# A change to a kernel

A Trainium2 kernel in raw Bass for eight cores. Each change is traced through the code before it is run; then its result is given, and at the end why.

## The inputs

From the reference program:

~~~python
kernel_name = 'mk_seq_postln_d1_jaxref_2048_0b6d9c'
~~~

The reference program's inputs, by name, type and shape, before any split over the cores:

~~~text
L0_attn_x: float32 [4, 2048, 2048]
L0_attn_w_q: float32 [2048, 2048]
L0_attn_w_k: float32 [2048, 2048]
L0_attn_w_v: float32 [2048, 2048]
L0_attn_w_o: float32 [2048, 2048]
L0_attn_gate: float32 [1]
L0_attn_memories: float32 [4, 2048, 2048]
L0_attn_memory_norms: float32 [4, 2048]
L0_ffn_w_up: float32 [4096, 2048]
L0_ffn_w_down: float32 [2048, 4096]
~~~

## The kernel

This version passes the check below. Parts that the changes do not touch are left out, as marked.

~~~python
import math
import numpy as np
import ml_dtypes
from contextlib import ExitStack
import concourse.bass as bass
import concourse.mybir as mybir
from concourse.bass_utils import run_bass_kernel_spmd
F32 = mybir.dt.float32
BF16 = mybir.dt.bfloat16
F8 = mybir.dt.float8e4
ALU = mybir.AluOpType
AX = mybir.AxisListType
AF = mybir.ActivationFunctionType
BF = ml_dtypes.bfloat16
D = 2048
S = 2048
M4 = 4
DI = 4096
NCK = 16
NCI = 32
OWN = 1024
CH = 512
ATT_SCALE = float(128) ** -0.5
LN_EPS = 1e-5
MAGIC = 12582912.0
ATT_EPS = 1e-6
Q_EPS = 1e-5
NB8 = 8
QUNITS = ([(oc, 0) for oc in range(4)] + [(oc, 1) for oc in range(4)]
          + [(oc, lc) for oc in range(4, NCK) for lc in (0, 1)]
          + [(oc, lc) for oc in range(NCK) for lc in (2, 3)])
NQ = len(QUNITS)
NPAIR = 8
NSTEP = 16 * NPAIR
MAG_Q, MAG_KV = 48, 14
SUM_STEP, THR_STEP, PIECE_STEP, LAST_PAIR = 45, 47, 50, 112
FIRST_MEM = {123: [0], 124: [1], 125: [2], 126: [3], 127: [4], 128: [5], 129: [6, 7]}
def beside(step):
    p, t = divmod(step, 16)
    if step >= NSTEP or (t >= 8 and p == NPAIR - 1):
        return [("m", 0, ss) for ss in FIRST_MEM.get(step, [])]
    return [("v", p, t), ("v", p, 8 + t)] if t < 8 else [("k", p + 1, t - 8)]
def cell_order():
    cells = [("k", 0, n) for n in range(8)]
    for step in range(NSTEP + 2):
        cells += beside(step)
        if step % 2 and step >= 3:
            cells.append(("o", (step - 3) // 2, 0))
        if step in (SUM_STEP, THR_STEP):
            cells.append(("w", step, 0))
    return {c: i for i, c in enumerate(cells)}
CELL = cell_order()
NA, NP = 30, 64
def build_program():
    nc = bass.Bass("TRN2", target_bir_lowering=False)
    dt = nc.dram_tensor
    xB = dt("xB", [4 * 128, NCK * CH], F32, kind="ExternalInput")
    x_own = dt("x_own", [OWN, D], F32, kind="ExternalInput")
    wqB = dt("wqB", [NCK * 128, NCK * 128], F32, kind="ExternalInput")
    wkB = dt("wkB", [8 * 128, NCK * 256], F32, kind="ExternalInput")
    wvB = dt("wvB", [8 * 128, NCK * 256], F32, kind="ExternalInput")
    woB = dt("woB", [4 * 128, NCK * CH], F32, kind="ExternalInput")
    memB = dt("memB", [16 * 128, NCK * CH], F32, kind="ExternalInput")
    mnB = dt("mnB", [128, NCK * M4], F32, kind="ExternalInput")
    wupB = dt("wupB", [8 * 128, NCK * CH], F32, kind="ExternalInput")
    wdnB = dt("wdnB", [4 * 128, NCI * CH], F32, kind="ExternalInput")
    gate = dt("gate", [1, 1], F32, kind="ExternalInput")
    maskc = dt("maskc", [128, 256], BF16, kind="ExternalInput")
    identb = dt("identb", [128, 128], BF16, kind="ExternalInput")
    ident4 = dt("ident4", [4, 4], F32, kind="ExternalInput")
    onesrf = dt("onesrf", [1, 128], F32, kind="ExternalInput")
    onescf = dt("onescf", [128, 1], F32, kind="ExternalInput")
    out = dt("out", [OWN, D], F32, kind="ExternalOutput")
    wup8 = dt("wup8", [8 * 128, NCK * CH], F8, kind="Internal")
    wdn8 = dt("wdn8", [4 * 128, NCI * CH], F8, kind="Internal")
    x2d = dt("x2d", [OWN, D], F32, kind="Internal")
    sigd = dt("sigd", [NCK * 128, OWN], BF16, kind="Internal")
    root = ExitStack()
    with root:
        def sem(name):
            return root.enter_context(nc.semaphore(name))
        base = (int(nc.sbuf_base) + 31) // 32 * 32
        def tile(name, parts, cols, dtype, at):
            return nc.alloc_sbuf_tensor_at(name, [parts, cols], dtype, offset=base + at)
        idb = tile("idb", 128, 128, BF16, 212544)
        onerf = tile("onerf", 1, 128, F32, 212000)
        onecf = tile("onecf", 128, 1, F32, 211968)
        gb = tile("gb", 128, 2, F32, 211680)
        wtilb = tile("wtilb", 128, M4, F32, 211648)
        coefb = tile("coefb", 128, 8 * M4, F32, 211520)
        rr = tile("rr", 1, 16, F32, 211456)
        swpart = tile("swpart", 128, 128, F32, 210816)
        swr = tile("swr", 1, 8, F32, 210464)
        mntf = tile("mntf", 128, NCK * M4, F32, 210176)
        mntb = tile("mntb", 128, NCK * M4, BF16, 210048)
        xTb = tile("xTb", 128, NCK * S, BF16, 0)
        wq = [tile("wq%d" % i, 128, NCK * 128, BF16, (131072 if i < 8 else 32768) + 4096 * i) for i in range(NCK)]
        qT = tile("qT", 128, NCK * OWN, BF16, 98304)
        lsT = tile("lsT", 128, NCK * OWN, BF16, 98304)
        qneg = [tile("qneg0", 128, CH, F32, 176128), tile("qneg1", 128, CH, F32, 178176)]
        qexp = [tile("qexp0", 128, CH, F32, 180224), tile("qexp1", 128, CH, F32, 182272)]
        sig = [tile("sig%d" % i, 128, CH, BF16, 184320 + 1024 * i) for i in range(3)]
        maskb = tile("maskb", 128, 256, BF16, 187392)
        nmax = tile("nmax", 128, 4, F32, 187904)
        den = tile("den", 128, 4, F32, 187936)
        rden = tile("rden", 128, 4, F32, 187968)
        sbar = tile("sbar", 128, NQ, F32, 188000)
        sbarF = tile("sbarF", 128, NCK, F32, 188256)
        id4 = tile("id4", 4, 4, F32, 188320)
        swst = [tile("swst%d" % i, 128, 1024, F32, 188416 + 4096 * i) for i in range(4)]
        rawT = tile("rawT", 4, OWN, F32, 204800)
        kw = tile("kw", 128, NCK * 256, BF16, 131072)
        vw = tile("vw", 128, NCK * 256, BF16, 139264)
        kT = [tile("kT0", 128, 2 * S, BF16, 147456), tile("kT1", 128, 2 * S, BF16, 65536)]
        vv = [tile("vv0", 128, 16 * 256, BF16, 155648), tile("vv1", 128, 16 * 256, BF16, 73728)]
        pt = [tile("pt0", 128, 16 * 256, BF16, 81920), tile("pt1", 128, 16 * 256, BF16, 90112)]
        pp = [tile("pp%d" % i, 128, S, BF16, 163840 + 4096 * i) for i in range(3)]
        sigT = tile("sigT", 128, NCK * OWN, BF16, 131072)
        ring = (0, 16384, 32768, 188416)
        memt = [tile("mem%d" % i, 128, NCK * CH, BF16, at) for i, at in enumerate(ring)]
        acc = [tile("acc0", 128, 8 * CH, F32, 49152), tile("acc1", 128, 8 * CH, F32, 81920)]
        mtok = tile("mtok", 128, 8 * CH, BF16, 65536)
        wstA = [tile("wstA0", 128, 2048, F32, 188416), tile("wstA1", 128, 2048, F32, 196608)]
        wstM = [tile("wstM0", 128, 2048, F32, 163840), tile("wstM1", 128, 2048, F32, 73728)]
        tnb = tile("tnb", 128, 2048, BF16, 176128)
        tout = [tile("tout0", 128, 2048, F8, 180224), tile("tout1", 128, 2048, F8, 182272)]
        wos = [tile("wos%d" % i, 128, NCK * CH, BF16, 16384 * i) for i in range(4)]
        yb = [tile("yb0", 128, D, F32, 180224), tile("yb1", 128, D, F32, 188416)]
        mag = tile("mag", 128, D, F32, 196608)
        xq = tile("xq", 128, D, BF16, 204800)
        xqT = tile("xqT", 128, 8 * D, BF16, 65536)
        wup = [tile("wup%d" % j, 128, NCK * CH, F8, 131072 + 8192 * j if j < 6 else 98304 + 8192 * (j - 6))
               for j in range(8)]
        wdn = [tile("wdn%d" % u, 128, NCI * CH, F8, at) for u, at in enumerate((65536, 81920, 114688, 98304))]
        rA, rB, rC = (tile("r%d" % i, 128, DI, BF16, at) for i, at in enumerate((57344, 180224, 188416)))
        rbuf = [rA, rB, rC, rB, rC, rB, rC, rB]
        sq = [tile("sq0", 128, 1024, F32, 196608), tile("sq1", 128, 1024, F32, 200704)]
        rq = [tile("rq0", 128, 1024, BF16, 204800), tile("rq1", 128, 1024, BF16, 206848)]
        rqT = [tile("rqT%d" % ss, 128, DI, BF16, 8192 * ss) for ss in range(8)]
        yd = [tile("yd%d" % i, 128, D, F32, 131072 + 8192 * i) for i in range(4)]
        magc = tile("magc", 128, 1, F32, 208896)
        sw4 = tile("sw4", 128, 4, F32, 208928)
        swupb, swdnb, thrup, thrdn = (sw4[:, i:i + 1] for i in range(4))
        st1 = tile("st1", 128, 48, F32, 209056)
        mv1 = tile("mv1", 128, 16, F32, 209248)
        mv2 = tile("mv2", 128, 16, F32, 209312)
        pm = tile("pm", 128, 16, F32, 209376)
        c8 = [tile("c8_%d" % i, 128, 8, F32, 209440 + 32 * i) for i in range(17)]
        (ve1, sd1, rs1, nb1, mx1, qs1, f1, rm2, hm2, ih2, s2c, hh2, f2, ve2, sd2, rs2, nb2) = c8
        ps_all = root.enter_context(nc.psum_tensor("ps_all", [128, 4096], F32))
        ps = [ps_all[:, i * 512:(i + 1) * 512] for i in range(8)]
        psb_all = ps_all.bitcast(BF16)
        psb = [psb_all[:, i * 1024:(i + 1) * 1024] for i in range(8)]
        v_own, s_own = sem("v_own"), sem("s_own")
        owned = {"v": 0, "s": 0}
        def vset(ins):
            owned["v"] += 1
            ins.then_inc(v_own, 1)
            nc.vector.wait_ge(v_own, owned["v"])
        def sset(ins):
            owned["s"] += 1
            ins.then_inc(s_own, 1)
            nc.scalar.wait_ge(s_own, owned["s"])
# ... lines 164 to 169 left out
        mem_in = [sem("mem_in%d" % i) for i in range(4)]
        q_mm, q_cp, q_ev, q_relu, q_exp, raw_mm, raw_v = (
            sem(n) for n in ("q_mm", "q_cp", "q_ev", "q_relu", "q_exp", "raw_mm", "raw_v"))
        sig_st = [sem("sig_st%d" % i) for i in range(3)]
        s_mm, mx_v, p_s, n_v, tb_mm, pt_ev = (
            sem(n) for n in ("s_mm", "mx_v", "p_s", "n_v", "tb_mm", "pt_ev"))
# ... lines 176 to 197 left out
        WO, UP, DN = 0, 32, 96
        def bank_of(c):
            return 2 + c % 6
        def piece(i):
            if i < 32:
                j, c = divmod(i, 4)
                return wup8, wupB, j, c * 2048
            u, c = divmod(i - 32, 8)
            return wdn8, wdnB, u, c * 2048
        def pieces_m(i):
            return NA + max(0, min(NP - NA, (NP - NA) * (i - 4) // 96))
        def mem_slot(k):
            return k % 4 if k else 3
        def mem_full(k):
            return 16 * 4 * len([i for i in range(k + 1) if mem_slot(i) == mem_slot(k)])
        areas, last_in, before = [], {0: -1, 1: -1}, []
        for step in range(NSTEP):
            j = step % 8
            area = (0, 1) if j >= 4 else (step % 2,)
            areas.append(area)
            before.append(max(last_in[a] for a in area))
            for a in area:
                last_in[a] = step
        def scores(step):
            n = 128 * (step % 8 + 1)
            if len(areas[step]) == 2:
                return ps_all[:, 0:2048].rearrange("p (w c) -> p w c", w=2)[:, :, 0:n]
            a = areas[step][0] * 1024
            return ps_all[:, a:a + 1024].rearrange("p (w c) -> p w c", w=2)[:, :, 0:n]
        pieces_of, piece_end = [], []
        for step in range(NSTEP):
            blocks = 2 * (step % 8 + 1)
            first = piece_end[-1] if piece_end else 0
            todo = [(s0, min(s0 + 8, blocks)) for s0 in range(0, blocks, 8)]
            pieces_of.append([(first + i, s0, s1) for i, (s0, s1) in enumerate(todo)])
            piece_end.append(first + len(todo))
        def pool_program(g):
            def chunk(lc):
                for dq in range(4):
                    g.dma_start(xTb[:, lc * 8192 + dq * 2048: lc * 8192 + (dq + 1) * 2048],
                                xB.ap()[lc * 128:(lc + 1) * 128, dq * 2048:(dq + 1) * 2048]
                                ).then_inc(x_in[lc] if lc else x0_in[dq], 16)
            def query_weights(oc):
                g.dma_start(wq[oc][:], wqB.ap()[oc * 128:(oc + 1) * 128, :]).then_inc(wq_in[oc], 16)
            query_weights(0)
            chunk(0)
            for oc in range(1, 4):
                query_weights(oc)
            g.dma_start(mntb[:], mnB.ap()).then_inc(mn_in, 16)
            chunk(1)
            for oc in range(4, NCK):
                query_weights(oc)
            chunk(2)
            chunk(3)
            for p in range(NPAIR):
                if p:
                    g.wait_ge(ac_mm, CELL["k", p - 1, 7] + 1)
                else:
                    g.wait_ge(q_mm, 32 + 4)
                g.dma_start(kw[:], wkB.ap()[p * 128:(p + 1) * 128, :]).then_inc(k_in, 16)
                if p:
                    g.wait_ge(ac_mm, CELL["v", p - 1, 15] + 1)
                else:
                    g.wait_ge(q_mm, 32 + 8)
                g.dma_start(vw[:], wvB.ap()[p * 128:(p + 1) * 128, :]).then_inc(v_in, 16)
            def memory(k):
                for dq in range(4):
                    g.dma_start(memt[mem_slot(k)][:, dq * 2048:(dq + 1) * 2048],
                                memB.ap()[k * 128:(k + 1) * 128, dq * 2048:(dq + 1) * 2048]
                                ).then_inc(mem_in[mem_slot(k)], 16)
            def sigma(dcs):
                for dc in dcs:
                    g.dma_start(sigT[:, dc * OWN:(dc + 1) * OWN], sigd.ap()[dc * 128:(dc + 1) * 128, :]
                                ).then_inc(sig_in, 16)
            g.wait_ge(th_v, NA)
            memory(0)
            for i in range(3):
                g.wait_ge(sig_st[i], 16 * len(range(i, 32, 3)))
            g.wait_ge(ac_mm, CELL["k", 7, 7] + 1)
            sigma(range(0, 4))
            g.wait_ge(s_mm, LAST_PAIR)
            sigma(range(8, 12))
            g.wait_ge(ac_mm, CELL["o", 55, 0] + 1)
            sigma(range(12, 16))
            g.wait_ge(ac_mm, CELL["v", 7, 15] + 1)
            sigma(range(4, 8))
            for k in range(1, 16):
                if k == 3:
                    g.wait_ge(ac_mm, CELL["m", 0, 7] + 1)
                elif k >= 5:
                    g.wait_ge(m_mm, 8 * (k - 4))
                memory(k)
            for ht in range(4):
                g.wait_ge(m_mm, (8 * 12, 8 * 13, 8 * 14, 8 * 14)[ht])
                if ht == 3:
                    g.wait_ge(m_ev, 24)
                for dq in range(4):
                    g.dma_start(wos[ht][:, dq * 2048:(dq + 1) * 2048],
                                woB.ap()[ht * 128:(ht + 1) * 128, dq * 2048:(dq + 1) * 2048]
                                ).then_inc(wo_in[ht], 16)
            g.wait_ge(th_v, NP)
            g.wait_ge(wt_st[0], 16 * (NP // 2))
            g.wait_ge(wt_st[1], 16 * (NP // 2))
            for b in range(2):
                if b:
                    g.wait_ge(m_mm, 120)
                g.dma_start(yb[b][:], x_own.ap()[b * 128:(b + 1) * 128, :]).then_inc(xr_in[b], 16)
            for j in range(6):
                g.dma_start(wup[j][:], wup8.ap()[j * 128:(j + 1) * 128, :]).then_inc(wu_in[j], 16)
            def keep(b):
                g.wait_ge(x2_s, b + 1)
                g.dma_start(x2d.ap()[b * 128:(b + 1) * 128, :], yb[b % 2][:]).then_inc(x2_st[b % 2], 16)
            for b in range(6):
                keep(b)
                g.wait_ge(x2_st[b % 2], 16 * (b // 2 + 1))
                g.wait_ge(mag_s, b + 1)
                g.dma_start(yb[b % 2][:], x_own.ap()[(b + 2) * 128:(b + 3) * 128, :]).then_inc(xr_in[b % 2], 16)
            keep(6)
            g.wait_ge(cell_mm, UP)
            for j in (6, 7):
                g.dma_start(wup[j][:], wup8.ap()[j * 128:(j + 1) * 128, :]).then_inc(wu_in[j], 16)
            keep(7)
            g.wait_ge(cell_mm, UP + 32)
            g.dma_start(wdn[0][:], wdn8.ap()[0:128, :]).then_inc(wd_in[0], 16)
            g.dma_start(wdn[2][:], wdn8.ap()[256:384, :]).then_inc(wd_in[2], 16)
            g.wait_ge(cell_mm, UP + 48)
            g.dma_start(wdn[1][:, 0:8192], wdn8.ap()[128:256, 0:8192]).then_inc(wd_in[1], 16)
            g.wait_ge(cell_mm, DN)
            g.dma_start(wdn[1][:, 8192:16384], wdn8.ap()[128:256, 8192:16384]).then_inc(wd_in[1], 16)
            g.wait_ge(x2_st[0], 64)
            g.wait_ge(x2_st[1], 64)
            g.dma_start(yd[0][:], x2d.ap()[0:128, :]).then_inc(x2_in[0], 16)
            g.dma_start(wdn[3][:], wdn8.ap()[384:512, :]).then_inc(wd_in[3], 16)
            for ss in range(1, 8):
                if ss >= 4:
                    g.wait_ge(out_st[ss % 4], 16)
                g.dma_start(yd[ss % 4][:], x2d.ap()[ss * 128:(ss + 1) * 128, :]).then_inc(x2_in[ss % 4], 16)
        def sync_program(sy):
            for dst, given in ((idb, identb), (onerf, onesrf), (onecf, onescf), (id4, ident4),
                               (maskb, maskc), (mntf, mnB)):
                sy.dma_start(dst[:], given.ap()).then_inc(const_in, 16)
            sy.dma_start(gb[0:1, 0:1], gate.ap()).then_inc(const_in, 16)
            for n in range(32):
                oc, lc = QUNITS[n]
                sy.wait_ge(q_ev, n + 1)
                sy.dma_start(sigd.ap()[oc * 128:(oc + 1) * 128, lc * CH:(lc + 1) * CH], sig[n % 3][:]
                             ).then_inc(sig_st[n % 3], 16)
            for i in range(128):
                buf = i % 4
                if i >= 4:
                    sy.wait_ge(sw_red, i - 3)
                if i < 64:
                    rb, chb = divmod(i, 8)
                    part = wupB.ap()[rb * 128:(rb + 1) * 128, chb * 1024:(chb + 1) * 1024]
                else:
                    rb, chb = divmod(i - 64, 16)
                    part = wdnB.ap()[rb * 128:(rb + 1) * 128, chb * 1024:(chb + 1) * 1024]
                sy.dma_start(swst[buf][:], part).then_inc(sw_in[buf], 16)
            sy.wait_ge(sw_red, 128)
            def fetch(i):
                kept, given, row, col = piece(i)
                wst = wstA if i < NA else wstM
                sy.dma_start(wst[i % 2][:], given.ap()[row * 128:(row + 1) * 128, col:col + 2048]
                             ).then_inc(wt_in[i % 2], 16)
            fetch(0)
            fetch(1)
            for i in range(NP):
                kept, given, row, col = piece(i)
                if i + 2 == NA:
                    sy.wait_ge(n_v, NSTEP)
                    sy.wait_ge(ac_mm, len(CELL))
                sy.wait_ge(th_v, i + 1)
                sy.dma_start(kept.ap()[row * 128:(row + 1) * 128, col:col + 2048], tout[i % 2][:]
                             ).then_inc(wt_st[i % 2], 16)
                if i + 2 < NP:
                    fetch(i + 2)
            for ss in range(8):
                sy.wait_ge(ob_s, ss + 1)
                sy.dma_start(out.ap()[ss * 128:(ss + 1) * 128, :], yd[ss % 4][:]).then_inc(out_st[ss % 4], 16)
            for i in range(4):
                sy.wait_ge(out_st[i], 32)
        def tensor_program(t):
            def raw(n):
                oc, lc = QUNITS[n]
                t.wait_ge(mn_in, 16)
                t.wait_ge(q_ev, n + 1)
                t.matmul(ps[6 + lc][0:M4, 0:CH], mntb[:, oc * M4:(oc + 1) * M4], sig[n % 3][:],
                         start=(oc == 0), stop=(oc == NCK - 1)).then_inc(raw_mm, 1)
            for n, (oc, lc) in enumerate(QUNITS):
                t.wait_ge(wq_in[oc], 16)
                if n >= 4:
                    t.wait_ge(q_ev, n - 3)
                if lc:
                    t.wait_ge(x_in[lc], 64)
                for dc in range(NCK):
                    if n == 0 and dc % 4 == 0:
                        t.wait_ge(x0_in[dc // 4], 16)
                    mm = t.matmul(ps[n % 4][:, 0:CH], wq[oc][:, dc * 128:(dc + 1) * 128],
                                  xTb[:, lc * 8192 + dc * CH: lc * 8192 + (dc + 1) * CH],
                                  start=(dc == 0), stop=(dc == NCK - 1))
                mm.then_inc(q_mm, 1)
                if 2 <= n < 34:
                    raw(n - 2)
            def free_cell(cell):
                i = CELL[cell]
                if i >= 2:
                    t.wait_ge(ac_ev, i - 1)
                return ps[4 + i % 2]
            def keys(p, n):
                hip, st = divmod(n, 4)
                t.wait_ge(k_in, 16 * (p + 1))
                dst = free_cell(("k", p, n))
                for dc in range(NCK):
                    mm = t.matmul(dst[:, 0:CH], kw[:, dc * 256 + hip * 128: dc * 256 + hip * 128 + 128],
                                  xTb[:, st * 8192 + dc * CH: st * 8192 + (dc + 1) * CH],
                                  start=(dc == 0), stop=(dc == NCK - 1))
                mm.then_inc(ac_mm, 1)
            def values(p, kb):
                t.wait_ge(v_in, 16 * (p + 1))
                dst = free_cell(("v", p, kb))
                c0 = (kb // 4) * 8192 + (kb % 4) * 128
                for dc in range(NCK):
                    mm = t.matmul(dst[:, 0:256], xTb[:, c0 + dc * CH: c0 + dc * CH + 128],
                                  vw[:, dc * 256:(dc + 1) * 256], start=(dc == 0), stop=(dc == NCK - 1))
                mm.then_inc(ac_mm, 1)
            for n in range(8):
                keys(0, n)
                if n == 1:
                    t.wait_ge(q_ev, NQ)
                    t.wait_ge(g_sig, 1)
                    t.matmul(ps[2][:, 0:1], onerf[:, :], rr[0:1, 15:16], start=True, stop=True).then_inc(g_mm, 1)
                    t.wait_ge(sg_all, 1)
                    for oc in range(NCK):
                        mm = t.matmul(ps[0][0:1, 0:M4], sbarF[:, oc:oc + 1], mntf[:, oc * M4:(oc + 1) * M4],
                                      start=(oc == 0), stop=(oc == NCK - 1))
                    mm.then_inc(rel_mm, 1)
                if n == 4:
                    t.wait_ge(wt_v, 1)
                    t.matmul(ps[1][:, 0:M4], onerf[:, :], rr[0:1, 9:13], start=True, stop=True).then_inc(wt_mm, 1)
                    t.wait_ge(raw_v, 2)
                    for ss in range(8):
                        mm = t.matmul(ps[3][:, ss * M4:(ss + 1) * M4], rawT[0:M4, ss * 128:(ss + 1) * 128],
                                      id4[0:M4, 0:M4], start=True, stop=True)
                    mm.then_inc(rawt_mm, 1)
            t.wait_ge(coef_v, 8)
            t.wait_ge(g_v, 1)
            def retrieve(k, ss, dst):
                for dc in range(NCK):
                    mm = t.matmul(dst[:, 0:CH], sigT[:, dc * OWN + ss * 128: dc * OWN + (ss + 1) * 128],
                                  memt[mem_slot(k)][:, dc * CH:(dc + 1) * CH],
                                  start=(dc == 0), stop=(dc == NCK - 1))
                return mm
            def scored(step):
                p, h, j = step // 16, step // 8, step % 8
                n = 128 * (j + 1)
                if step % 16 == 0:
                    t.wait_ge(ac_ev, CELL["k", p, 7] + 1)
                if before[step] >= 0:
                    t.wait_ge(p_s, before[step] + 1)
                dst = scores(step)
                k0 = (h % 2) * S
                qq = qT[:, h * OWN + j * 128: h * OWN + (j + 1) * 128]
                for w in range(2):
                    for c0 in range(0, n, CH):
                        c1 = min(n, c0 + CH)
                        t.matmul(dst[:, w, c0:c1], qq, kT[p % 2][:, k0 + w * OWN + c0: k0 + w * OWN + c1],
                                 start=True, stop=(c1 < n))
                for w in range(2):
                    mm = t.matmul(dst[:, w, n - 128:n], idb[:], maskb[:, w * 128:(w + 1) * 128],
                                  start=False, stop=True)
                mm.then_inc(s_mm, 1)
            def weights_turned(step):
                n = 128 * (step % 8 + 1)
                t.wait_ge(n_v, step + 1)
                for b, s0, s1 in pieces_of[step]:
                    if b >= 2:
                        t.wait_ge(pt_ev, b - 1)
                    for s_ in range(s0, s1):
                        c0 = (s_ % 2) * n + (s_ // 2) * 128
                        mm = t.transpose(psb[6 + b % 2][:, (s_ - s0) * 128:(s_ - s0 + 1) * 128],
                                         pp[step % 3][:, c0:c0 + 128], idb[:])
                    mm.then_inc(tb_mm, 1)
            def outputs(i):
# ... lines 481 to 487 left out
                for s_ in range(blocks):
                    kb = (s_ % 2) * 8 + s_ // 2
                    c0 = 0 if s_ < blocks - 2 else 128
                    mm = t.matmul(dst[:, c0:256], vv[p % 2][:, kb * 256 + (h % 2) * 128: kb * 256 + (h % 2) * 128 + 128],
                                  pt[i % 2][:, s_ * 256 + c0:(s_ + 1) * 256],
                                  start=(s_ == 0), stop=(s_ == blocks - 1))
                mm.then_inc(ac_mm, 1)
            for step in range(NSTEP + 2):
                if step < NSTEP:
                    scored(step)
                for kind, p_, n in beside(step):
                    if kind == "k":
                        keys(p_, n)
                    elif kind == "v":
                        values(p_, n)
                    else:
                        t.wait_ge(sig_in, 256)
                        t.wait_ge(mem_in[mem_slot(0)], mem_full(0))
# ... lines 506 to 521 left out
            def turned(oc):
                t.wait_ge(m_ev, 32 * (oc // 4 + 1) - 8)
                if oc >= 2:
                    t.wait_ge(t_ev, oc - 1)
                for ss in range(8):
                    c0 = ss * CH + (oc % 4) * 128
                    mm = t.transpose(psb[6 + oc % 2][:, ss * 128:(ss + 1) * 128], mtok[:, c0:c0 + 128], idb[:])
                mm.then_inc(t_mm, 1)
# ... lines 530 to 538 left out
            def cell_bank(c):
                if c >= 6:
                    t.wait_ge(cell_ev, c - 5)
                return ps[bank_of(c)]
            def projected(ss, ht, dcs):
                for dc in dcs:
                    mm = t.matmul(ps[bank_of(WO + 4 * ss + ht)],
                                  lsT[:, dc * OWN + ss * 128: dc * OWN + (ss + 1) * 128],
                                  wos[ht][:, dc * CH:(dc + 1) * CH],
                                  start=(dc == 0), stop=(dc == NCK - 1))
                return mm
            def x_turned(ss):
                t.wait_ge(xq_v, ss + 1)
                for h2 in range(2):
                    i = 2 * ss + h2
                    if i >= 2:
                        t.wait_ge(tr_ev, i - 1)
                    for j in range(8):
                        dc = h2 * 8 + j
                        mm = t.transpose(psb[i % 2][:, j * 128:(j + 1) * 128],
                                         xq[:, dc * 128:(dc + 1) * 128], idb[:])
                    mm.then_inc(tr_mm, 1)
# ... lines 561 to 582 left out
            def r_turned(ss, k):
                n = 4 * ss + k
                t.wait_ge(rq_v, n + 1)
                t.wait_ge(tr_ev, 16 + n - 1)
                for j in range(8):
                    mm = t.transpose(psb[n % 2][:, j * 128:(j + 1) * 128],
                                     rq[n % 2][:, j * 128:(j + 1) * 128], idb[:])
                mm.then_inc(tr_mm, 1)
# ... lines 591 to 606 left out
            for ss in range(8):
                t.wait_ge(tr_ev, 16 + 4 * (ss + 1))
                for u in range(4):
                    c = DN + 4 * ss + u
                    dst = cell_bank(c)
                    if ss == 0:
                        t.wait_ge(wd_in[u], 32 if u == 1 else 16)
                    for ic in range(NCI):
                        mm = t.matmul(dst, rqT[ss][:, ic * 128:(ic + 1) * 128],
# ... lines 616 to 621 left out
        def scalar_program(s):
            s.wait_ge(const_in, 112)
            s.activation(rr[0:1, 15:16], gb[0:1, 0:1], AF.Sigmoid).then_inc(g_sig, 1)
            for n in range(NQ):
                s.wait_ge(q_mm, n + 1)
                if n >= 2:
                    s.wait_ge(q_ev, n - 1)
                s.activation(qneg[n % 2][:], ps[n % 4][:, 0:CH], AF.Relu, scale=-1.0).then_inc(q_relu, 1)
                s.wait_ge(q_relu, n + 1)
                s.activation(qexp[n % 2][:], qneg[n % 2][:], AF.Exp, scale=-1.0).then_inc(q_exp, 1)
            def taken(cell):
# ... lines 633 to 637 left out
                    dst, given = kT[p % 2][:, hip * S + st * CH: hip * S + (st + 1) * CH], bank[:, 0:CH]
                elif kind == "m":
                    s.wait_ge(ac_mm, i + 1)
                    s.activation(acc[0][:, n * CH:(n + 1) * CH], bank[:, 0:CH], AF.Copy,
                                 scale=coefb[:, n * M4:n * M4 + 1]).then_inc(ac_ev, 1)
                    return
                elif kind == "v":
                    dst, given = vv[p % 2][:, n * 256:(n + 1) * 256], bank[:, 0:256]
                elif kind == "o":
                    h, two = divmod(p, 4)
                    dst, given = lsT[:, h * OWN + two * 256: h * OWN + (two + 1) * 256], bank[:, 0:256]
                if kind == "w":
                    dst, given = (swr[0:1, 0:2], bank[0:1, 0:2]) if p == SUM_STEP else (sw4[:, 0:4], bank[:, 0:4])
                s.wait_ge(ac_mm, i + 1)
                s.activation(dst, given, AF.Copy).then_inc(ac_ev, 1)
            def weights_taken(step):
                i, half = divmod(step, 2)
                for b, s0, s1 in pieces_of[step]:
                    s.wait_ge(tb_mm, b + 1)
                    if i >= 2:
                        s.wait_ge(ac_mm, CELL["o", i - 2, 0] + 1)
                    dst = pt[i % 2][:, s0 * 256:s1 * 256].rearrange("p (c w) -> p c w", w=256)
                    s.activation(dst[:, :, half * 128:(half + 1) * 128],
                                 psb[6 + b % 2][:, 0:(s1 - s0) * 128].rearrange("p (c w) -> p c w", w=128), AF.Copy
                                 ).then_inc(pt_ev, 1)
            def rel_weights():
                s.wait_ge(rel_v, 1)
                s.activation(rr[0:1, 9:13], rr[0:1, 5:9], AF.Exp).then_inc(rel_exp, 1)
            for n in range(8):
                taken(("k", 0, n))
                if n == 1:
                    rel_weights()
            s.wait_ge(coef_v, 8)
            for step in range(NSTEP + 3):
                cells = beside(step)
                if 2 <= step <= NSTEP + 1:
                    weights_taken(step - 2)
                if step % 2 == 0 and step >= 4:
                    taken(("o", (step - 4) // 2, 0))
                if step - 1 in (SUM_STEP, THR_STEP):
                    taken(("w", step - 1, 0))
                if len(cells) == 2 and step < NSTEP:
                    taken(cells.pop(0))
                if step < NSTEP:
                    n = 128 * (step % 8 + 1)
                    s.wait_ge(mx_v, step + 1)
                    if step >= 3:
                        s.wait_ge(tb_mm, piece_end[step - 3])
                    s.activation(pp[step % 3][:, 0:2 * n].rearrange("p (w c) -> p w c", w=2), scores(step), AF.Exp,
                                 bias=nmax[:, step % 4:step % 4 + 1], accum_out=den[:, step % 4:step % 4 + 1]
                                 ).then_inc(p_s, 1)
                for cell in cells:
                    taken(cell)
            def x_taken(ss):
                for h2 in range(2):
                    i = 2 * ss + h2
                    s.wait_ge(tr_mm, i + 1)
                    s.activation(xqT[:, ss * D + h2 * 1024: ss * D + (h2 + 1) * 1024],
                                 psb[i % 2][:, 0:1024], AF.Copy).then_inc(tr_ev, 1)
            s.wait_ge(th_v, NP)
            for b in range(8):
                y = yb[b % 2][:]
                s.wait_ge(l1a_v, b + 1)
                s.activation(sd1[:, b:b + 1], ve1[:, b:b + 1], AF.Sqrt).then_inc(l1_s, 1)
                s.wait_ge(l1b_v, b + 1)
                s.activation(y, y, AF.Identity, bias=nb1[:, b:b + 1], scale=rs1[:, b:b + 1]).then_inc(x2_s, 1)
                if b:
                    x_taken(b - 1)
                s.wait_ge(l1c_v, b + 1)
                if b:
                    s.wait_ge(xq_v, b)
                s.activation(mag[:], y, AF.Identity, bias=magc[:, 0:1], scale=qs1[:, b:b + 1]).then_inc(mag_s, 1)
            x_taken(7)
            def r_taken(ss, k):
                n = 4 * ss + k
                s.wait_ge(tr_mm, 16 + n + 1)
                s.activation(rqT[ss][:, k * 1024:(k + 1) * 1024], psb[n % 2][:, 0:1024], AF.Copy
                             ).then_inc(tr_ev, 1)
            for ss in range(8):
                s.wait_ge(s2_v, ss + 1)
                for k in range(4):
                    n = 4 * ss + k
                    if n >= 2:
                        s.wait_ge(rq_v, n - 1)
                    s.activation(sq[n % 2][:], rbuf[ss][:, k * 1024:(k + 1) * 1024], AF.Square,
                                 scale=s2c[:, ss:ss + 1]).then_inc(sq_s, 1)
                    if k >= 2:
                        r_taken(ss, k - 2)
                r_taken(ss, 2)
                r_taken(ss, 3)
            for b in range(8):
                y = yd[b % 4][:]
                s.wait_ge(l2a_v, b + 1)
                s.activation(sd2[:, b:b + 1], ve2[:, b:b + 1], AF.Sqrt).then_inc(l2_s, 1)
                s.wait_ge(l2b_v, b + 1)
                s.activation(y, y, AF.Identity, bias=nb2[:, b:b + 1], scale=rs2[:, b:b + 1]).then_inc(ob_s, 1)
        def vector_program(v):
            def magnitude(i):
                buf = i % 4
                v.wait_ge(sw_in[buf], 16 * (i // 4 + 1))
                v.reduce_sum(swpart[:, i:i + 1], swst[buf][:], AX.X, apply_absolute_value=True
                             ).then_inc(sw_red, 1)
            mags = 0
            for n, (oc, lc) in enumerate(QUNITS):
                if lc < 2:
                    v.wait_ge(q_relu, n + 1)
                    v.tensor_single_scalar(qT[:, oc * OWN + lc * CH: oc * OWN + (lc + 1) * CH],
                                           ps[n % 4][:, 0:CH], ATT_SCALE, ALU.mult).then_inc(q_cp, 1)
                v.wait_ge(q_exp, n + 1)
                if n >= 3:
                    v.wait_ge(q_ev, n - 2)
                    v.wait_ge(raw_mm, min(32, n - 2))
                    v.wait_ge(sig_st[n % 3], 16 * len(range(n % 3, min(n, 32), 3)))
                v.scalar_tensor_tensor(sig[n % 3][:], ps[n % 4][:, 0:CH], 0.0, qexp[n % 2][:], ALU.max, ALU.add,
                                       accum_out=sbar[:, oc * 4 + lc: oc * 4 + lc + 1]).then_inc(q_ev, 1)
                if n == 34:
                    v.wait_ge(raw_mm, 32)
                    for lc_ in range(2):
                        v.tensor_copy(rawT[0:M4, lc_ * CH:(lc_ + 1) * CH], ps[6 + lc_][0:M4, 0:CH]
                                      ).then_inc(raw_v, 1)
                for _ in range(1 + n % 2 if n >= NQ - 32 else 0):
                    magnitude(mags)
                    mags += 1
            v.wait_ge(q_ev, NQ)
            vset(v.tensor_reduce(sbarF[:], sbar[:].rearrange("p (c l) -> p c l", l=4), AX.X, ALU.add))
            v.nop().then_inc(sg_all, 1)
            v.wait_ge(g_mm, 1)
            vset(v.tensor_copy(gb[:, 0:1], ps[2][:, 0:1]))
            v.tensor_scalar(gb[:, 1:2], gb[:, 0:1], -1.0, 1.0, ALU.mult, ALU.add).then_inc(g_v, 1)
            v.wait_ge(rel_mm, 1)
            vset(v.tensor_single_scalar(rr[0:1, 0:M4], ps[0][0:1, 0:M4], 1.0 / S, ALU.mult))
            vset(v.reduce_max(rr[0:1, 4:5], rr[0:1, 0:M4], AX.X))
            v.tensor_single_scalar(rr[0:1, 5:9], rr[0:1, 0:M4], rr[0:1, 4:5], ALU.subtract).then_inc(rel_v, 1)
            v.wait_ge(rel_exp, 1)
            vset(v.reduce_sum(rr[0:1, 13:14], rr[0:1, 9:13], AX.X))
            vset(v.reciprocal(rr[0:1, 14:15], rr[0:1, 13:14]))
            v.tensor_single_scalar(rr[0:1, 9:13], rr[0:1, 9:13], rr[0:1, 14:15], ALU.mult).then_inc(wt_v, 1)
            v.wait_ge(wt_mm, 1)
            vset(v.tensor_copy(wtilb[:], ps[1][:, 0:M4]))
            v.wait_ge(rawt_mm, 1)
            vset(v.tensor_single_scalar(coefb[:], ps[3][:, 0:8 * M4], ATT_EPS, ALU.max))
            vset(v.reciprocal(coefb[:], coefb[:]))
            for ss in range(8):
                v.tensor_mul(coefb[:, ss * M4:(ss + 1) * M4], coefb[:, ss * M4:(ss + 1) * M4], wtilb[:]
                             ).then_inc(coef_v, 1)
            for _ in range(MAG_KV):
                magnitude(mags)
                mags += 1
            v.wait_ge(g_v, 1)
            def divided(step):
                c = step % 4
                n = 128 * (step % 8 + 1)
                v.wait_ge(p_s, step + 1)
                vset(v.reciprocal(rden[:, c:c + 1], den[:, c:c + 1]))
                v.tensor_scalar(pp[step % 3][:, 0:2 * n], pp[step % 3][:, 0:2 * n], rden[:, c:c + 1], gb[:, 1:2],
                                ALU.mult, ALU.mult).then_inc(n_v, 1)
            def mean_parts():
                v.wait_ge(sw_red, 128)
                vset(v.reduce_sum(pm[:, 0:1], swpart[:, 0:64], AX.X))
                v.reduce_sum(pm[:, 1:2], swpart[:, 64:128], AX.X).then_inc(swred_v, 1)
            def thresholds():
                v.wait_ge(ac_ev, CELL["w", SUM_STEP, 0] + 1)
                vset(v.tensor_scalar(swr[0:1, 2:4], swr[0:1, 0:2], 1.0 / (D * DI), Q_EPS, ALU.mult, ALU.max))
                v.tensor_single_scalar(swr[0:1, 4:6], swr[0:1, 2:4], 0.5, ALU.mult).then_inc(swsc_v, 1)
            def ternary_half(n):
                i, second = divmod(n, 2)
                thr = thrup if i < 32 else thrdn
                wst = (wstA if i < NA else wstM)[i % 2]
                if not second:
                    v.wait_ge(wt_in[i % 2], 16 * (i // 2 + 1))
                    if i:
                        v.wait_ge(th_v, i)
                    vset(v.tensor_scalar(tnb[:], wst[:], -1.0, thr, ALU.mult, ALU.is_gt))
                else:
                    if i >= 2:
                        v.wait_ge(wt_st[i % 2], 16 * (i // 2))
                    v.scalar_tensor_tensor(tout[i % 2][:], wst[:], thr, tnb[:],
                                           ALU.is_gt, ALU.subtract, saturate=False).then_inc(th_v, 1)
            halves = 0
            for step in range(NSTEP):
                c = step % 4
                v.wait_ge(s_mm, step + 1)
                v.tensor_reduce(nmax[:, c:c + 1], scores(step), AX.XY, ALU.max, negate=True).then_inc(mx_v, 1)
                if step:
                    divided(step - 1)
                for _ in range(min(2 if step % 8 < 4 else 1, 128 - mags)):
                    magnitude(mags)
                    mags += 1
                if step == SUM_STEP - 1:
                    mean_parts()
                if step == SUM_STEP + 1:
                    thresholds()
                if step == PIECE_STEP - 1:
                    v.wait_ge(ac_ev, CELL["w", THR_STEP, 0] + 1)
                if step >= PIECE_STEP and halves < 2 * NA:
                    ternary_half(halves)
                    halves += 1
            divided(NSTEP - 1)
            v.memset(magc[:], MAGIC)
            def gated(oc):
                cols = slice(oc * OWN, (oc + 1) * OWN)
                v.wait_ge(t_mm, oc + 1)
                v.scalar_tensor_tensor(lsT[:, cols], psb[6 + oc % 2][:, 0:1024], gb[:, 0:1], lsT[:, cols],
                                       ALU.mult, ALU.add).then_inc(t_ev, 1)
            v.wait_ge(ac_ev, len(CELL))
            for i in range(120):
                k, ss = divmod(i + 8, 8)
                et, m = divmod(k, 4)
                coef = coefb[:, ss * M4 + m:ss * M4 + m + 1]
                sums = acc[min(et, 1)][:, ss * CH:(ss + 1) * CH]
                v.wait_ge(m_mm, i + 1)
                if m and i >= 8:
                    v.wait_ge(m_ev, i - 7)
                if m == 0:
                    v.tensor_scalar(sums, ps[i % 6][:, 0:CH], coef, None, ALU.mult).then_inc(m_ev, 1)
                elif m < 3:
                    v.scalar_tensor_tensor(sums, ps[i % 6][:, 0:CH], coef, sums, ALU.mult, ALU.add).then_inc(m_ev, 1)
                else:
                    if et:
                        v.wait_ge(t_mm, 4 * et)
                    v.scalar_tensor_tensor(mtok[:, ss * CH:(ss + 1) * CH], ps[i % 6][:, 0:CH], coef, sums,
                                           ALU.mult, ALU.add).then_inc(m_ev, 1)
                if k >= 4 and m == 0 and ss >= 2 and ss % 2 == 0:
                    gated(k - 4 + ss // 2 - 1)
                if k >= 4 and m == 1 and ss == 0:
                    gated(k - 5 + 3)
                for piece_ in range(pieces_m(i), pieces_m(i + 1)):
                    ternary_half(2 * piece_)
                    ternary_half(2 * piece_ + 1)
            for oc in range(12, 16):
                gated(oc)
            def wo_cell(ss, ht):
                c = WO + 4 * ss + ht
                y = yb[ss % 2][:, ht * CH:(ht + 1) * CH]
                if ht == 0:
                    v.wait_ge(xr_in[ss % 2], 16 * (ss // 2 + 1))
                v.wait_ge(cell_mm, c + 1)
                v.tensor_tensor(y, ps[bank_of(c)], y, ALU.add).then_inc(cell_ev, 1)
                v.wait_ge(cell_ev, c + 1)
                s0 = (ss % 2) * 24 + ht * 6
                vset(v.bn_stats(st1[:, s0:s0 + 6], y))
            def ln1_moments(b):
                vset(v.bn_aggr(mv1[:, 2 * b:2 * b + 2], st1[:, (b % 2) * 24:(b % 2) * 24 + 24]))
                v.tensor_single_scalar(ve1[:, b:b + 1], mv1[:, 2 * b + 1:2 * b + 2], LN_EPS, ALU.add
                                       ).then_inc(l1a_v, 1)
            def ln1_scale(b):
                v.wait_ge(l1_s, b + 1)
                vset(v.reciprocal(rs1[:, b:b + 1], sd1[:, b:b + 1]))
                v.tensor_scalar(nb1[:, b:b + 1], mv1[:, 2 * b:2 * b + 1], -1.0, rs1[:, b:b + 1],
                                ALU.mult, ALU.mult).then_inc(l1b_v, 1)
            def x_scale(b):
                v.wait_ge(x2_s, b + 1)
                vset(v.reduce_max(mx1[:, b:b + 1], yb[b % 2][:], AX.X, apply_absolute_value=True))
                vset(v.tensor_single_scalar(mx1[:, b:b + 1], mx1[:, b:b + 1], Q_EPS, ALU.max))
                vset(v.reciprocal(qs1[:, b:b + 1], mx1[:, b:b + 1]))
                v.tensor_single_scalar(qs1[:, b:b + 1], qs1[:, b:b + 1], 127.0, ALU.mult).then_inc(l1c_v, 1)
                vset(v.tensor_scalar(f1[:, b:b + 1], mx1[:, b:b + 1], 1.0 / 127.0, swupb,
                                     ALU.mult, ALU.mult))
            def x_whole(b):
                v.wait_ge(mag_s, b + 1)
                if b:
                    v.wait_ge(tr_mm, 2 * b)
                v.tensor_single_scalar(xq[:], mag[:], MAGIC, ALU.subtract).then_inc(xq_v, 1)
            def ln1_step(b, ht):
                if ht == 0:
                    ln1_scale(b)
                elif ht == 1:
                    x_scale(b)
                elif ht == 3:
                    x_whole(b)
# ... lines 908 to 913 left out
            def up_cell(ss, j):
                c = UP + 8 * ss + j
                if j == 0 and ss >= 1:
                    v.wait_ge(sq_s, 4 * ss - 4)
                    v.wait_ge(x2_st[0], 64)
                    v.wait_ge(x2_st[1], 64)
                v.wait_ge(cell_mm, c + 1)
                v.tensor_scalar(rbuf[ss][:, j * CH:(j + 1) * CH], ps[bank_of(c)], 0.0, None, ALU.max, ALU.max,
                                accum_out=pm[:, (ss % 2) * 8 + j:(ss % 2) * 8 + j + 1]).then_inc(cell_ev, 1)
            def r_scale(ss):
                one = slice(ss, ss + 1)
                v.wait_ge(cell_ev, UP + 8 * ss + 8)
                vset(v.reduce_max(rm2[:, one], pm[:, (ss % 2) * 8:(ss % 2) * 8 + 8], AX.X))
                vset(v.tensor_scalar(hm2[:, one], rm2[:, one], f1[:, one], math.sqrt(Q_EPS), ALU.mult, ALU.max))
                vset(v.reciprocal(ih2[:, one], hm2[:, one]))
                v.tensor_scalar(s2c[:, one], ih2[:, one], f1[:, one], math.sqrt(127.0), ALU.mult, ALU.mult
                                ).then_inc(s2_v, 1)
                vset(v.tensor_scalar(hh2[:, one], hm2[:, one], hm2[:, one], 1.0 / 127.0, ALU.mult, ALU.mult))
                vset(v.tensor_scalar(f2[:, one], hh2[:, one], swdnb, None, ALU.mult))
            def r_whole(ss, k):
                n = 4 * ss + k
                v.wait_ge(sq_s, n + 1)
                v.wait_ge(tr_mm, 16 + max(0, n - 1))
                v.tensor_scalar(rq[n % 2][:], sq[n % 2][:], MAGIC, MAGIC, ALU.add, ALU.subtract).then_inc(rq_v, 1)
# ... lines 938 to 945 left out
            def down_cell(ss, u):
                c = DN + 4 * ss + u
                y = yd[ss % 4][:, u * CH:(u + 1) * CH]
                if u == 0:
                    v.wait_ge(x2_in[ss % 4], 16 * (ss // 4 + 1))
                v.wait_ge(cell_mm, c + 1)
                v.scalar_tensor_tensor(y, ps[bank_of(c)], f2[:, ss:ss + 1], y, ALU.mult, ALU.add
                                       ).then_inc(cell_ev, 1)
                v.wait_ge(cell_ev, c + 1)
                s0 = (ss % 2) * 24 + u * 6
                vset(v.bn_stats(st1[:, s0:s0 + 6], y))
# ... lines 957 to 978 left out
def own_rows(h):
    return np.concatenate([np.arange(b * 128, (b + 1) * 128) for b in range(h, 16, 2)])
def _mask(h):
    p = np.arange(128)
    tri = np.where(p[None, :] <= p[:, None], 0.0, -1e9)
    other = np.full((128, 128), -1e9 if h == 0 else 0.0)
    return np.concatenate([tri, other], axis=1).astype(BF)
_CONSTS = None
def _consts():
    global _CONSTS
    if _CONSTS is None:
        _CONSTS = {
            "identb": np.eye(128, dtype=BF),
            "ident4": np.eye(4, dtype=np.float32),
            "onesrf": np.ones((1, 128), np.float32),
            "onescf": np.ones((128, 1), np.float32),
        }
    return _CONSTS
def _blocked(w, width):
    rows, cols = w.shape
    b = w.reshape(rows // 128, 128, cols // width, width).transpose(2, 1, 0, 3)
    return np.ascontiguousarray(b.reshape(cols // width * 128, rows // 128 * width))
# ... lines 1001 to 1033 left out
~~~

## The check

Each version is built for the chip and then run in the instruction-level simulator with its race detector on. The run must end, and the outputs must be finite and agree with the reference within bounds. A version can fail by a data race, a semaphore race, a deadlock, NaN or inf, wrong values, a read of memory that it has not written, or a refusal by the build. The simulator fills memory that was never written with NaN and refuses most reads of bytes that still belong to an earlier tile. The race detector takes semaphore waits and drains, with what follows from them, as order. Queue order serves between TensorE's matmuls and transposes, except in the row-tile case below; on another engine it does not order a compute instruction's write after an earlier compute instruction's read, whatever the distance. It also counts as data races, when nothing orders them, two engines on one PSUM bank and 32-partition quadrant, reads included; two matmuls from different row tiles of one tiling mode into one bank and quadrant; and two Pool instructions in which different Q7 cores both read or both write the same 16 partitions, the cores being counted from each operand's start partition. A wait on an engine's compute instruction covers its earlier compute instructions. Most reads of SBUF or PSUM bytes last written under another tensor's name are refused, padding included.

## Change 1, to the kernel above

~~~diff
--- before.py
+++ after.py
@@ -32,7 +32,7 @@
 NQ = len(QUNITS)
 NPAIR = 8
 NSTEP = 16 * NPAIR
-MAG_Q, MAG_KV = 48, 14
+MAG_Q, MAG_KV = 57, 5
 SUM_STEP, THR_STEP, PIECE_STEP, LAST_PAIR = 45, 47, 50, 112
 FIRST_MEM = {123: [0], 124: [1], 125: [2], 126: [3], 127: [4], 128: [5], 129: [6, 7]}
 def beside(step):
@@ -337,12 +337,7 @@
                                (maskb, maskc), (mntf, mnB)):
                 sy.dma_start(dst[:], given.ap()).then_inc(const_in, 16)
             sy.dma_start(gb[0:1, 0:1], gate.ap()).then_inc(const_in, 16)
-            for n in range(32):
-                oc, lc = QUNITS[n]
-                sy.wait_ge(q_ev, n + 1)
-                sy.dma_start(sigd.ap()[oc * 128:(oc + 1) * 128, lc * CH:(lc + 1) * CH], sig[n % 3][:]
-                             ).then_inc(sig_st[n % 3], 16)
-            for i in range(128):
+            def fetch_magnitude(i):
                 buf = i % 4
                 if i >= 4:
                     sy.wait_ge(sw_red, i - 3)
@@ -353,6 +348,18 @@
                     rb, chb = divmod(i - 64, 16)
                     part = wdnB.ap()[rb * 128:(rb + 1) * 128, chb * 1024:(chb + 1) * 1024]
                 sy.dma_start(swst[buf][:], part).then_inc(sw_in[buf], 16)
+            fetched = 0
+            for n in range(32):
+                oc, lc = QUNITS[n]
+                sy.wait_ge(q_ev, n + 1)
+                sy.dma_start(sigd.ap()[oc * 128:(oc + 1) * 128, lc * CH:(lc + 1) * CH], sig[n % 3][:]
+                             ).then_inc(sig_st[n % 3], 16)
+                if n >= 20:
+                    while fetched < 4 + sum(1 + i % 2 for i in range(NQ - 38, n)):
+                        fetch_magnitude(fetched)
+                        fetched += 1
+            for i in range(fetched, 128):
+                fetch_magnitude(i)
             sy.wait_ge(sw_red, 128)
             def fetch(i):
                 kept, given, row, col = piece(i)
@@ -755,7 +762,7 @@
                     for lc_ in range(2):
                         v.tensor_copy(rawT[0:M4, lc_ * CH:(lc_ + 1) * CH], ps[6 + lc_][0:M4, 0:CH]
                                       ).then_inc(raw_v, 1)
-                for _ in range(1 + n % 2 if n >= NQ - 32 else 0):
+                for _ in range(1 + n % 2 if n >= NQ - 38 else 0):
                     magnitude(mags)
                     mags += 1
             v.wait_ge(q_ev, NQ)
~~~

### Trace

1. Hunks in order.
 - `MAG_Q, MAG_KV = 57, 5`, formerly 48, 14. The visible use is `for _ in range(MAG_KV)` in `vector_program`.
 - In `sync_program`, the body of the 128-trip fetch loop becomes `fetch_magnitude(i)`. It touches `swst[i % 4]`, `sw_red`, `sw_in[i % 4]`.
 - The `sigd` store loop now issues some fetches from n = 20 on. The rest follow in `range(fetched, 128)`. It touches `q_ev`, `sig`, `sig_st` and the above.
 - In `vector_program`, the query loop calls `magnitude` from n >= NQ - 38 instead of NQ - 32. It touches `swst`, `swpart`, `sw_in`, `sw_red`.

2. Counts. `QUNITS` holds 4 + 4 + 24 + 32 = 64 units, so NQ = 64. Before, n ran 32..63: 16 ones and 16 twos give 48. Now n runs 26..63: 38 trips, 19 even and 19 odd, 19 + 38 = 57. This equals the new `MAG_Q`. 57 + 5 = 62 and 48 + 14 = 62, so `mags` enters the step loop at the same value. From there 66 remain. Each eight steps take 12, so steps 0..39 take 60 and steps 40, 41, 42 take 6. All 128 are issued before `mean_parts()` at step 44, where `v.wait_ge(sw_red, 128)` stands. The columns `swpart[:, i:i + 1]` are each written once, i = 0..127. This closes.

3. Does the sync loop fetch each index once? The bound is `4 + sum(1 + i % 2 for i in range(26, n))`.
 - n = 20..26: bound 4, so fetches 0..3 go out at n = 20 and nothing after that until 27.
 - n = 27: bound 5, fetch 4.
 - n = 28: bound 7, fetches 5, 6.
 - n = 29: bound 8, fetch 7.
 - n = 30: bound 10, fetches 8, 9.
 - n = 31: bound 11, fetch 10.
 - The tail covers 11..127.
 The generator's `i` is local to it, and `fetch_magnitude` takes its own argument. The upB/dnB split at i = 64 is unchanged. All 128 indices are fetched, in order.

4. Can sync block on `sw_red` while vector needs a later sync store? Fetch i waits `sw_red >= i - 3`, and sync at n has already waited `q_ev >= n + 1`, which vector raises in trip n. Magnitudes of trip n - 1 were issued on vector ahead of that.
 - n = 27: fetch 4 needs 1; trip 26 issued magnitude 0.
 - n = 28: fetches 5, 6 need 2 and 3; trips 26, 27 issued 3.
 - n = 29: fetch 7 needs 4; trip 28 makes 4.
 - n = 30: fetches 8, 9 need 5 and 6; trip 29 makes 6.
 - n = 31: fetch 10 needs 7; trip 30 makes 7.
 Each wait is met by work that precedes the `q_ev` increment sync has seen. Sync is never held there on something that needs it to advance.

5. The other direction: does vector wait on a fetch that sync has placed behind a wait vector must still satisfy?
 - Trip 26: magnitude 0, fetched at sync n = 20.
 - Trip 27: magnitudes 1, 2; trip 28: magnitude 3; the same early fetches.
 - Trip 29: magnitudes 4, 5. They need sync n = 27 and n = 28, which need `q_ev` 28 and 29; trip 28 gives 29.
 - Trip 30: magnitude 6, from sync n = 28.
 - Trip 31: magnitudes 7, 8, from sync n = 29 and 30, needing `q_ev` 31; trip 30 gives it.
 - Trip 32: magnitude 9, from sync n = 30.
 - Trip 33: magnitudes 10, 11. Fetch 10 is at sync n = 31 (`q_ev` 32, trip 31). Fetch 11 is first in the tail and needs `sw_red` 8; trip 31 makes 9.
 From there a fetch i waits only on magnitude i - 4, while vector consumes in order. No cycle appears.

6. Could the `sig_st` waits close a cycle? Vector trip n waits for the store of unit n - 3: `16 * len(range(n % 3, min(n, 32), 3))`. Trip 30 wants store 27, which is issued in sync trip 27 before fetch 4. Trip 31 wants store 28, issued after fetch 4; fetch 4 needs `sw_red` 1 from trip 26. Trip 32 wants store 29, behind fetches 5 and 6, which need 3 from trip 27. Trip 34 wants store 31, behind fetches 8 and 9, which need 6 from trip 29. Each is earlier vector work. TensorE's `raw(n - 2)` waits `q_ev` only and does not meet sync. No hang here.

7. Is `swst` free that early? It occupies 188416 to 188416 + 16384 = 204800, offsets from `base`. Below it, `id4` starts at 188320 and takes 16 bytes; above it, `rawT` starts at 204800. `wq` occupies 131072..163840 and 65536..98304, `xTb` 0..65536, `qT` 98304..131072, and the qneg/qexp/sig area ends at 187392. The aliases `memt[3]`, `wstA`, `yb1`, `mag`, `rC`, `sq` come later: `wstA` is filled after `sy.wait_ge(sw_red, 128)`, and `memory(0)` after `g.wait_ge(th_v, NA)`. No earlier tenant exists for the sooner fetches to collide with.

8. Buffer reuse and semaphore ambiguity. The fetch of i into `swst[i % 4]` overwrites what magnitude i - 4 read; `sw_red >= i - 3` means magnitudes 0..i - 4 are complete, a real wait, not queue order. Vector reads after `sw_in[buf] >= 16 * (i // 4 + 1)`. The Trainium skill's DMA page says two DMAs in flight on one semaphore can fill each other's count. Here fetch i + 4 is issued only after magnitude i, which waited fetch i's full 16, so one DMA per `sw_in[buf]` is in flight. Likewise store n on `sig_st[n % 3]` follows `q_ev` n + 1, raised after vector waited on store n - 3. Both semaphores stay unambiguous.

9. Neighbours on vector. The added `reduce_sum` in trips 26..31 reads `swst` and writes a private `swpart` column; the next trip touches `qT`, PSUM banks, `sig`, `sbar`. No shared bytes, no PSUM operand, and the same fp32 form as at the later trips, so it is legal. The `swpart` columns meet their first printed reader in `mean_parts` after `sw_red >= 128`. No hazard is added.

10. Removed waits. The old loop ran all stores before any fetch, but nothing printed depends on that order: Pool waits `sig_st[i]` at 16 * 11, 11, 10, and 32 stores still increment them. Values are the same reductions, only earlier. `outputs`, `taken` and other partly omitted bodies are not in the edited path. No fault was found. The riskiest new access is fetch 4 into `swst[0]` inside the store loop, closed by `sy.wait_ge(sw_red, i - 3)` met from trip 26. The forecast is a run that ends and agrees with the reference.

Verdict before the run: it passes the check (chance of passing: 96 in 100).

### Result

The version passed the check. It also gave the right result on a Trainium2 chip.

## Why change 1 passed

A near version deadlocked:

~~~text
DeadlockException: Deadlock detected!
simulate(): machine quiescent with 5 timeline(s) still parked — deadlock:
  Core 0: DVE waits for SP, SP waits for DVE.
  Core 0: DVE is stuck at I-16645 (EventSemaphore, just before kernel.py:738): sw_in0 (Sem131) is 0 and must be >= 16. SP I-514 (DMACopy, kernel.py:355) would add 16, but comes 10 instructions after I-504, where SP is stuck; 31 more instructions would add to it.
  Core 0: SP is stuck at I-504 (EventSemaphore, just before kernel.py:343): q_ev (Sem141) is 27 and must be >= 28. DVE I-16653 (TensorScalarPtr, kernel.py:751) would add 1, but comes 8 instructions after I-16645, where DVE is stuck; 36 more instructions would add to it.
[cut]
~~~

From that version to this one:

~~~diff
--- before.py
+++ after.py
@@ -338,10 +338,5 @@
                 sy.dma_start(dst[:], given.ap()).then_inc(const_in, 16)
             sy.dma_start(gb[0:1, 0:1], gate.ap()).then_inc(const_in, 16)
-            for n in range(32):
-                oc, lc = QUNITS[n]
-                sy.wait_ge(q_ev, n + 1)
-                sy.dma_start(sigd.ap()[oc * 128:(oc + 1) * 128, lc * CH:(lc + 1) * CH], sig[n % 3][:]
-                             ).then_inc(sig_st[n % 3], 16)
-            for i in range(128):
+            def fetch_magnitude(i):
                 buf = i % 4
                 if i >= 4:
@@ -354,4 +349,16 @@
                     part = wdnB.ap()[rb * 128:(rb + 1) * 128, chb * 1024:(chb + 1) * 1024]
                 sy.dma_start(swst[buf][:], part).then_inc(sw_in[buf], 16)
+            fetched = 0
+            for n in range(32):
+                oc, lc = QUNITS[n]
+                sy.wait_ge(q_ev, n + 1)
+                sy.dma_start(sigd.ap()[oc * 128:(oc + 1) * 128, lc * CH:(lc + 1) * CH], sig[n % 3][:]
+                             ).then_inc(sig_st[n % 3], 16)
+                if n >= 20:
+                    while fetched < 4 + sum(1 + i % 2 for i in range(NQ - 38, n)):
+                        fetch_magnitude(fetched)
+                        fetched += 1
+            for i in range(fetched, 128):
+                fetch_magnitude(i)
             sy.wait_ge(sw_red, 128)
             def fetch(i):
~~~

The most fragile place is trip 26 of the query loop in `vector_program`, where `n >= NQ - 38` now calls `magnitude(0)`. That call waits on `sw_in[0]` before trip 27 can raise `q_ev` to 28.

The near version keeps `for i in range(128)` after the whole store loop. Its SP is stuck where `q_ev` is 27 and must be >= 28, the store of n = 27. DVE is stuck with `sw_in0` at 0. Fetch 0 (I-514) comes 10 instructions after I-504, which fits five remaining stores of a wait and a DMA each. Trip 27's increment, I-16653, lies behind DVE's wait. That closes the cycle.

In the passing version `if n >= 20:` with `while fetched < 4 + ...` issues fetches 0 to 3 at n = 20, six trips before the first of them is needed. The sum then runs only over `range(NQ - 38, n)`, so fetch i at store n needs `sw_red >= i - 3` from magnitudes issued before trip n. At n = 28, fetches 5 and 6 need 2 and 3, and trips 26 and 27 made 3. At n = 31, fetch 10 needs 7, and trips 26 to 30 made 7.

The rule comes from the code and the message: each engine's stream stops at an unmet wait, and the two may not be stopped at once, each waiting on what the other holds behind its own wait.

The trace in hindsight. Steps 4, 5 and 6 decided it. They test both directions of the SP–DVE dependence and the `sig_st` path, and the near run's deadlock is the cycle that step 5 asks about. Recounted: 19 + 38 = 57 magnitudes, bounds 4, 5, 7, 8, 10, 11 for n = 26 to 31, and store totals 11, 11, 10 all agree with the code. One clause is false: step 6 says that `raw(n - 2)` waits `q_ev` only, but `raw` also has `t.wait_ge(mn_in, 16)`. Pool's load of `mntb` raises that semaphore, so the step's conclusion that `raw` does not meet sync still holds. Step 10 sets aside `outputs` and `taken`, partly left out, as outside the edited path. The result settles that none of their hidden lines fails in the simulator, and the separate chip run gave the right result.

To carry over. When a consumer is moved earlier in one engine's loop, check that the fetch it waits for is issued by the other engine ahead of any wait on a later trip of that loop, and that each fetch's own reuse wait is met by earlier trips.
